# A change to a kernel

A Trainium2 kernel in raw Bass. Each change is traced through the code before it is run; then its result is given, and at the end why.

## The inputs

The reference program's inputs, by name, type and shape:

~~~text
x: float32 [64, 64, 1024]
itok_B_78_3631: int32 [64]
itok_B_0_7: int32 [64]
itok_B_2182_4065: int32 [64]
_lenS: int32 [64]
L0_cond_log_dt: float32 [64]
L0_cond_C: float32 [64, 64, 2]
L0_cond_log_A_real: float32 [64, 64]
L0_cond_A_imag: float32 [64, 64]
L0_cond_D: float32 [64]
L1_cond_W_sess: float32 [8, 64, 128]
L1_cond_b_sess: float32 [8, 128]
L1_cond_W2: float32 [128, 64]
L1_cond_b2: float32 [64]
~~~

## The kernel

This version passes the check below.

~~~python
import math
from contextlib import ExitStack
import concourse.bass as bass
from concourse import mybir
F32 = mybir.dt.float32
F32R = mybir.dt.float32r
I32 = mybir.dt.int32
F16 = mybir.dt.float16
ALU = mybir.AluOpType
ACT = mybir.ActivationFunctionType
B, C, T = 64, 64, 1024
N = 64
HID, SESS = 128, 8
P = 128
HALF = T // 2
CH = T // P
DUOS = CH // 2
SPLIT = CH - 3
RAD = 32
KPAD = T + P
QUAD = 4
ROUNDS = C // QUAD
AHEAD = 2
GROUP = 8
BODIES = C // GROUP
PAIRS = C // 2
PG = GROUP // 2
STEPS = 2 * PAIRS
LEAD = 3
MAGIC = 1.5 * 2.0 ** 23
TURN = 6.283185
INV_TURN = 1.0 / (2.0 * math.pi)
LN2_HI = 0.693359375
LN2_LO = math.log(2.0) - LN2_HI
def need(eng, sem, value):
    if isinstance(value, int) and value <= 0:
        return
    eng.wait_ge(sem, value)
def build_program(nc, x, len1, sid, len2, chans, log_dt, cc, log_a, a_imag, dskip, w_sess, b_sess, w2, b2, out):
    kr = nc.dram_tensor("kr", (C, KPAD), F32, kind="Internal").ap()
    xcd = nc.dram_tensor("xcd", (B, C, T), F32, kind="Internal").ap()
    wsd = nc.dram_tensor("wsd", (SESS, C, 2, HID), F32, kind="Internal").ap()
    xc_rows = xcd.rearrange("b c t -> (b c) t")
    out_rows = out.rearrange("b c t -> (b c) t")
    toeplitz = bass.AP(kr.tensor, 0, [[KPAD, C], [1, P], [1, T]])
    def chunk_rows(rows, q, h, g):
        view = bass.AP(rows.tensor, 0, [[2 * T, PAIRS], [T, 2], [P, 2], [C * T, B], [2 * P, DUOS], [1, P]])
        return view[bass.ds(q, 1), h, g ^ h].rearrange("q b m t -> (q b) m t")
    ctx = ExitStack()
    with ctx:
        def sb(name, shape, dt=F32):
            return ctx.enter_context(nc.sbuf_tensor(name, shape, dt))
        def sem(name):
            return ctx.enter_context(nc.semaphore(name))
        ident = sb("ident", [P, P])
        row_t = sb("row_t", [P, T], F16)
        len1_i = sb("len1_i", [P, 1], I32)
        duo_t = sb("duo_t", [P, DUOS, P], F16)
        limit = sb("limit", [P, 2])
        sids = sb("sids", [1, B], I32)
        cols = sb("cols", [P, PAIRS, 4])
        w2_s = sb("w2_s", [HID, C])
        b2_col = sb("b2_col", [P, 1])
        ones = sb("ones", [P, P])
        duo_i = sb("duo_i", [P, DUOS, P], I32)
        chan_i = sb("chan_i", [P, 1], I32)
        chan_of = sb("chan_of", [P, 1])
        ints = sb("ints", [P, 3, B], I32)
        ints_f = sb("ints_f", [P, 3, B])
        sess_i = sb("sess_i", [SESS, 1], I32)
        sess_of = sb("sess_of", [SESS, 1])
        onehot = sb("onehot", [SESS, B])
        bs = sb("bs", [SESS, HID])
        la = sb("la", [C, N])
        ai = sb("ai", [C, N])
        ccs = sb("ccs", [C, N, 2])
        ld = sb("ld", [C, 1])
        power = sb("power", [C, 1], I32)
        tiny = sb("tiny", [C, 4])
        dt_c = sb("dt_c", [C, 1])
        small = sb("small", [C, 18, N])
        stack = sb("stack", [C, 4, P])
        zrow = sb("zrow", [C, P])
        exps_i = sb("exps_i", [P, 2, RAD], I32)
        exps = sb("exps", [P, 2, RAD])
        par = sb("par", [P, 4, C])
        phase = sb("phase", [P, 4])
        mag = sb("mag", [P, 2, C, RAD])
        turns = sb("turns", [P, 2, QUAD, RAD])
        nearest = sb("nearest", [P, 3, QUAD, RAD])
        wave = sb("wave", [P, 3, QUAD, RAD])
        e1 = sb("e1", [P, QUAD, RAD])
        e2 = sb("e2", [P, QUAD, RAD])
        dplace = sb("dplace", [P, ROUNDS, RAD])
        krow = sb("krow", [P, RAD])
        xin = sb("xin", [P, PG, 2, DUOS, P])
        wf = sb("wf", [P, GROUP, T])
        wh = sb("wh", [P, 4, T], F32R)
        wl = sb("wl", [P, 4, T], F32R)
        xh = sb("xh", [P, 2, 2, CH * B], F32R)
        xl = sb("xl", [P, 2, 2, CH * B], F32R)
        xf = sb("xf", [P, 2, 2, CH * B])
        yst = sb("yst", [P, 2, 2, DUOS, P])
        xc = sb("xc", [P, PG, T])
        xch = sb("xch", [P, 4, HALF], F32R)
        xcl = sb("xcl", [P, 4, HALF], F32R)
        hid = sb("hid", [P, 2, 2, HALF])
        tmask = sb("tmask", [P, 2, HALF], F16)
        z = sb("z", [P, 2, T])
        cols_p = sb("cols_p", [P, PG, 4])
        wb = sb("wb", [P, PG, 2, 2, HID], F32R)
        row_i = xc[:, PG - 1, :].bitcast(I32)
        ws = xc[0:C, 0, :].rearrange("c (s n) -> c s n", n=HID)
        ws_parts = xc[0:C, 1:3, :].bitcast(F32R).rearrange("c v (s n) -> c s v n", n=HID)
        ps_t = ctx.enter_context(nc.psum_tensor("ps_t", [P, 2, 512], F32))
        ps_y = ctx.enter_context(nc.psum_tensor("ps_y", [P, 4, 512], F32))
        ps_k = ctx.enter_context(nc.psum_tensor("ps_k", [P, 2, 512], F32))
        ps_o = ps_t
        ps_h = ps_y[:].rearrange("p (s b) t -> p s b t", b=2)
        in_ld = sem("in_ld")
        in_la = sem("in_la")
        in_ai = sem("in_ai")
        in_len1 = sem("in_len1")
        in_ints = sem("in_ints")
        in_sids = sem("in_sids")
        in_late = sem("in_late")
        in_d = sem("in_d")
        ident_done = sem("ident_done")
        iota_done = sem("iota_done")
        exps_done = sem("exps_done")
        d_zero = sem("d_zero")
        chain = sem("chain")
        abs_done = sem("abs_done")
        red_half = sem("red_half")
        sin_half = sem("sin_half")
        stack_done = sem("stack_done")
        par_t = sem("par_t")
        par_done = sem("par_done")
        mag_arg = [sem(f"mag_arg{n}") for n in range(2)]
        mag_done = sem("mag_done")
        maker = sem("maker")
        wave_arg = sem("wave_arg")
        wave_done = sem("wave_done")
        sum_done = sem("sum_done")
        e_done = sem("e_done")
        k_done = sem("k_done")
        krow_done = sem("krow_done")
        k_pad = sem("k_pad")
        k_stored = sem("k_stored")
        onehot_done = sem("onehot_done")
        bias_mm = sem("bias_mm")
        limit_done = sem("limit_done")
        tables_done = sem("tables_done")
        x_loaded = [sem(f"x_loaded{n}") for n in range(PG)]
        w_loaded = [sem(f"w_loaded{n}") for n in range(PG)]
        w_first = sem("w_first")
        first_rows = sem("first_rows")
        next_rows = sem("next_rows")
        late_rows = sem("late_rows")
        xt_done = sem("xt_done")
        xh_done = sem("xh_done")
        xl_done = sem("xl_done")
        wh_done = sem("wh_done")
        wl_done = sem("wl_done")
        conv_done = sem("conv_done")
        y_done = sem("y_done")
        x_added = sem("x_added")
        last_added = sem("last_added")
        y_last = sem("y_last")
        y_stored = [sem(f"y_stored{n}") for n in range(2)]
        xc_loaded = [sem(f"xc_loaded{n}") for n in range(PG)]
        wb_loaded = [sem(f"wb_loaded{n}") for n in range(PG)]
        wb_zero = sem("wb_zero")
        in_ws = sem("in_ws")
        ws_upper = sem("ws_upper")
        ws_done = sem("ws_done")
        ws_stored = sem("ws_stored")
        cols_done = sem("cols_done")
        xch_done = sem("xch_done")
        xcl_done = sem("xcl_done")
        mm1_done = sem("mm1_done")
        hid_done = sem("hid_done")
        mm2_done = sem("mm2_done")
        tmask_done = sem("tmask_done")
        z_done = sem("z_done")
        out_done = sem("out_done")
        last_out = sem("last_out")
        stored = [sem(f"stored{n}") for n in range(2)]
        block = ctx.enter_context(nc.Block())
        def bodies_of(eng, body):
            body(0)
            with eng.Fori(1, BODIES - 1) as i:
                body(i)
            body(BODIES - 1)
        def steps_of(eng, step):
            for k in range(GROUP - LEAD, GROUP):
                step(-1, k)
            for k in range(GROUP):
                step(0, k)
            with eng.Fori(1, BODIES - 1) as i:
                for k in range(GROUP):
                    step(i, k)
            for k in range(GROUP):
                step(BODIES - 1, k)
        def makes(i):
            return not isinstance(i, int) or i < BODIES - 1
        def pair_exists(i, k):
            return not isinstance(i, int) or PG * i + k < PAIRS
        def exists(i, k):
            return not isinstance(i, int) or 0 <= GROUP * i + k < STEPS
        MAKER = 5
        def angles(eng, own_engine, j):
            TT, TS = own_engine.tensor_tensor, own_engine.tensor_scalar
            own = par[:, 0, bass.ds(j * QUAD, QUAD)]
            need(eng, e_done, j * 1)
            TT(turns[:], own.unsqueeze(1).unsqueeze(3).to_broadcast([P, 2, QUAD, RAD]),
               exps[:].unsqueeze(2).to_broadcast([P, 2, QUAD, RAD]), ALU.mult).then_inc(maker, 1)
            eng.wait_ge(maker, j * MAKER + 1)
            TS(nearest[:, 0:2], turns[:], phase[:, 0:1], MAGIC, ALU.add, ALU.add).then_inc(maker, 1)
            TS(nearest[:, 2], turns[:, 1], phase[:, 1:2], MAGIC, ALU.add, ALU.add).then_inc(maker, 1)
        first_channels, other_channels = slice(0, AHEAD * QUAD), slice(AHEAD * QUAD, C)
        def decay_arguments(own_engine, n):
            own = (first_channels, other_channels)[n]
            count = own.stop - own.start
            own_engine.tensor_tensor(
                mag[:, :, own, :], par[:, 1, own].unsqueeze(1).unsqueeze(3).to_broadcast([P, 2, count, RAD]),
                exps[:].unsqueeze(2).to_broadcast([P, 2, count, RAD]), ALU.mult).then_inc(mag_arg[n], 1)
        @block.sync
        def _(sp):
            sp.dma_start(ld[:], log_dt.rearrange("(h a) -> h a", a=1)).then_inc(in_ld, 16)
            sp.dma_start(la[:], log_a).then_inc(in_la, 16)
            def load_w(i, k):
                if k % 2 == 0:
                    sp.wait_ge(k_stored, i * 32 + (16 * (k // 2) + 16))
                src = toeplitz[bass.ds(i * GROUP + 2 * k, 2)].rearrange("h s c -> s h c")
                sp.dma_start(wf[:, 2 * (k % PG):2 * (k % PG) + 2, :], src).then_inc(w_loaded[k % PG], 16)
            def store_kernels(j):
                sp.wait_ge(krow_done, j + 1)
                sp.dma_start(kr[bass.ds(j * QUAD, QUAD), 0:T].rearrange("h (a b) -> h a b", b=RAD),
                             krow[:]).then_inc(k_stored, 16)
            def store_channel(i, k, h):
                last = isinstance(i, int) and i == BODIES - 1 and k == PG - 1
                if last and h == 1:
                    sp.wait_ge(last_added, 1)
                else:
                    sp.wait_ge(x_added, i * GROUP + (2 * k + h + 1))
                for g in range(2):
                    sp.dma_start(chunk_rows(xcd, i * PG + k, h, g), yst[g * B:(g + 1) * B, k % 2, h]
                                 ).then_inc(y_last if last else y_stored[k % 2], 16)
            def store_y(i, k):
                for h in range(2):
                    store_channel(i, k, h)
            def load_weights(i, k):
                for b in range(2):
                    s = sp.value_load(sids[0:1, bass.ds(i * GROUP + (2 * k + b), 1)], min_val=0, max_val=SESS - 1)
                    sp.dma_start(wb[b * C:(b + 1) * C, k % PG, b, :, :].bitcast(F32),
                                 wsd[bass.ds(s, 1)].rearrange("s c v n -> (s c) v n")).then_inc(wb_loaded[k % PG], 16)
            def load_first_x(k):
                for h in range(2):
                    for g in range(2):
                        sp.dma_start(xin[g * B:(g + 1) * B, k, h], chunk_rows(x, k, h, g)).then_inc(x_loaded[k], 16)
            load_first_x(0)
            sp.wait_ge(d_zero, 1)
            for q in range(QUAD):
                sp.dma_start(dplace[RAD * (q + 1) - 1:RAD * (q + 1), :, RAD - 1:RAD],
                             bass.AP(dskip.tensor, q, [[C, 1], [QUAD, ROUNDS], [1, 1]]),
                             allow_slow_non_contiguous=True).then_inc(in_d, 16)
            sp.dma_start(kr[:, T:KPAD], zrow[:]).then_inc(k_pad, 16)
            sp.dma_start(len1_i[:], bass.AP(len1.tensor, 0, [[0, 2], [1, B], [1, 1]])).then_inc(in_len1, 16)
            load_first_x(1)
            sp.wait_ge(k_pad, 16)
            store_kernels(0)
            sp.wait_ge(k_stored, 16)
            sp.dma_start(wf[:, 0, :], toeplitz[0]).then_inc(w_first, 16)
            sp.dma_start(wf[:, 1, :], toeplitz[1]).then_inc(w_loaded[0], 16)
            load_w(0, 1)
            store_kernels(1)
            load_first_x(2)
            for n, v in enumerate((len2, chans, sid)):
                sp.dma_start(ints[:, n, :], bass.AP(v.tensor, 0, [[0, P], [1, B]])).then_inc(in_ints, 16)
            sp.dma_start(sids[:], sid.rearrange("(a b) -> a b", a=1)).then_inc(in_sids, 16)
            sp.dma_start(bs[:], b_sess).then_inc(in_late, 16)
            sp.dma_start(w2_s[:], w2).then_inc(in_late, 16)
            sp.dma_start(b2_col[:], bass.AP(b2.tensor, 0, [[0, 2], [1, C], [1, 1]])).then_inc(in_late, 16)
            sp.dma_start(ws, w_sess.rearrange("s c n -> c s n")).then_inc(in_ws, 16)
            def body1(i):
                for k in range(PG):
                    if isinstance(i, int) and i == 0 and k == PG - 1:
                        sp.wait_ge(ws_done, 1)
                        for v in range(2):
                            sp.dma_start(wsd[:, :, v, :].rearrange("s c n -> c s n"), ws_parts[:, :, v, :].bitcast(F32)
                                         ).then_inc(ws_stored, 16)
                        sp.wait_ge(in_sids, 16)
                    if isinstance(i, int) and i == BODIES - 1 and k == PG - 2:
                        sp.wait_ge(ws_stored, 32)
                        for n in range(PG):
                            load_weights(0, n)
                    if pair_exists(i, k + 2):
                        load_w(i, k + 2)
                    if not (isinstance(i, int) and (i == 0 and k == 0 or i == BODIES - 1 and k == PG - 1)):
                        store_y(i - (k == 0), (k - 1) % PG)
                    if k % 2 == 1 and makes(i):
                        store_kernels(i * 2 + (k // 2 + AHEAD))
            bodies_of(sp, body1)
            store_y(BODIES - 1, PG - 2)
            xc_pairs = xc_rows.rearrange("(q b c) t -> b c q t", b=2, c=C)
            def load_rows(b, channels, pairs, done):
                sp.dma_start(xc[b * C + channels.start:b * C + channels.stop, pairs, :], xc_pairs[b, channels, pairs, :]
                             ).then_inc(done, 16)
            last_two = slice(C - 2, C)
            store_y(BODIES - 1, PG - 1)
            sp.wait_ge(y_stored[0], 64 * (PAIRS // 2))
            sp.wait_ge(y_stored[1], 64 * (PAIRS // 2 - 1))
            for b in range(2):
                load_rows(b, slice(0, C - 2), slice(0, 1), first_rows)
            sp.wait_ge(y_last, 64)
            for b in range(2):
                load_rows(b, last_two, slice(0, PG - 1), late_rows)
            for b in range(2):
                load_rows(b, slice(0, C - 2), slice(1, PG - 1), next_rows)
            def load_pair(i, k):
                need(sp, out_done, i * GROUP + (2 * (k - PG) + 2))
                sp.dma_start(xc[:, k % PG, :], xc_rows[bass.ds(i * (PG * P) + k * P, P), :]
                             ).then_inc(xc_loaded[k % PG], 16)
            def store_pair(i, k):
                sp.wait_ge(out_done, i * GROUP + (2 * k + 2))
                sp.dma_start(out_rows[bass.ds(i * (PG * P) + k * P, P), :], z[:, k % 2, :]
                             ).then_inc(stored[k % 2], 16)
            load_pair(0, PG - 1)
            def body2(i):
                for k in range(PG):
                    if pair_exists(i, k + PG):
                        load_pair(i, k + PG)
                    if pair_exists(i, k + 1):
                        store_pair(i, k)
                    if pair_exists(i, k + PG):
                        load_weights(i, k + PG)
            bodies_of(sp, body2)
            for n in range(2):
                sp.wait_ge(out_done if n == 0 else last_out, STEPS - 1 if n == 0 else 1)
                half = slice(n * HALF, (n + 1) * HALF)
                sp.dma_start(out_rows[(PAIRS - 1) * P:PAIRS * P, half], z[:, 1, half]).then_inc(stored[1 - n], 16)
            sp.wait_ge(stored[0], 16 * (PAIRS // 2 + 1))
            sp.wait_ge(stored[1], 16 * (PAIRS // 2))
        @block.gpsimd
        def _(pool):
            nc.gpsimd.memset(dplace[:], 0.0)
            nc.gpsimd.memset(zrow[:], 0.0).then_inc(d_zero, 1)
            nc.gpsimd.memset(ones[:], 1.0).then_inc(ident_done, 1)
            pool.wait_ge(ident_done, 1)
            nc.gpsimd.affine_select(out=ident[:], in_=ones[:], compare_op=ALU.is_equal, fill=0.0, base=0,
                                    pattern=[[-1, P]], channel_multiplier=1).then_inc(ident_done, 1)
            nc.gpsimd.iota(exps_i[:, 0, :], pattern=[[-1, RAD]], base=RAD - 1, channel_multiplier=0).then_inc(iota_done, 1)
            nc.gpsimd.iota(exps_i[:, 1, :], pattern=[[-RAD, RAD]], base=RAD * (RAD - 1),
                           channel_multiplier=0).then_inc(iota_done, 1)
            nc.gpsimd.iota(duo_i[:], pattern=[[2 * P, DUOS], [1, P]], base=0, channel_multiplier=0).then_inc(iota_done, 1)
            nc.gpsimd.iota(row_i, pattern=[[1, T]], base=0, channel_multiplier=0).then_inc(iota_done, 1)
            for n in range(2):
                pool.wait_ge(iota_done, 4 + n)
                nc.gpsimd.iota(chan_i[n * C:(n + 1) * C, :], pattern=[[0, 1]], base=0,
                               channel_multiplier=1).then_inc(iota_done, 1)
            pool.wait_ge(iota_done, 6)
            nc.gpsimd.iota(sess_i[:], pattern=[[0, 1]], base=0, channel_multiplier=1).then_inc(iota_done, 1)
            pool.wait_ge(iota_done, 2)
            nc.gpsimd.tensor_copy(exps[:], exps_i[:]).then_inc(exps_done, 1)
            pool.wait_ge(exps_done, 1)
            pool.wait_ge(par_done, 1)
            pool.wait_ge(chain, 1)
            angles(pool, nc.gpsimd, 0)
            decay_arguments(nc.gpsimd, 1)
            pool.wait_ge(mag_arg[1], 1)
            for b in range(2):
                nc.gpsimd.memset(wb[(1 - b) * C:(2 - b) * C, :, b, :, :].bitcast(F32), 0.0).then_inc(wb_zero, 1)
                pool.wait_ge(wb_zero, b + 1)
            def body1(i):
                for k in range(GROUP):
                    if isinstance(i, int) and i == BODIES - 1 and k == GROUP - 1:
                        break
                    pool.wait_ge(y_done, i * GROUP + (k + 1))
                    own = yst[:, (k // 2) % 2, k % 2]
                    nc.gpsimd.tensor_tensor(own, own, xin[:, k // 2, k % 2], ALU.add
                                            ).then_inc(x_added, 1)
            bodies_of(pool, body1)
            def body2(i):
                for k in range(GROUP):
                    if isinstance(i, int) and i == BODIES - 1 and k == GROUP - 1:
                        break
                    pool.wait_ge(z_done, i * GROUP + (k + 1))
                    half = slice((k % 2) * HALF, (k % 2 + 1) * HALF)
                    nc.gpsimd.tensor_tensor(z[:, (k // 2) % 2, half], z[:, (k // 2) % 2, half],
                                            xc[:, k // 2, half], ALU.add).then_inc(out_done, 1)
            bodies_of(pool, body2)
        @block.scalar
        def _(act):
            def load_x(i, k):
                need(act, x_added, i * GROUP + 2 * (k - PG + 1))
                for h in range(2):
                    for g in range(2):
                        act.dma_start(xin[g * B:(g + 1) * B, k % PG, h], chunk_rows(x, i * PG + k, h, g)
                                     ).then_inc(x_loaded[k % PG], 16)
            act.dma_start(ai[:], a_imag).then_inc(in_ai, 16)
            act.dma_start(ccs[:], cc).then_inc(in_ai, 16)
            act.wait_ge(in_la, 16)
            nc.scalar.activation(small[:, 0, :], la[:], ACT.Exp).then_inc(abs_done, 1)
            act.wait_ge(red_half, 1)
            nc.scalar.activation(small[:, 5, :], small[:, 1, :], ACT.Tanh, scale=0.5).then_inc(sin_half, 1)
            nc.scalar.activation(small[:, 6:8, :], small[:, 3:5, :], ACT.Sin, scale=TURN).then_inc(sin_half, 1)
            def waves(j):
                act.wait_ge(wave_arg, j * 2 + 1)
                nc.scalar.activation(wave[:, 0:2], wave[:, 0:2], ACT.Sin, scale=-TURN, bias=phase[:, 2:3]
                                     ).then_inc(wave_done, 1)
                act.wait_ge(wave_arg, j * 2 + 2)
                nc.scalar.activation(wave[:, 2], wave[:, 2], ACT.Sin, scale=-TURN, bias=phase[:, 3:4]
                                     ).then_inc(wave_done, 1)
            def decays(n):
                own = (first_channels, other_channels)[n]
                act.wait_ge(mag_arg[n], 1)
                nc.scalar.activation(mag[:, :, own, :], mag[:, :, own, :], ACT.Exp).then_inc(mag_done, 1)
            def split_x(i, k):
                act.wait_ge(xt_done, i * PG + (k + 1))
                need(act, conv_done, i * GROUP + (2 * k - 2))
                nc.scalar.copy(xf[:, k % 2], ps_t[:])
                nc.scalar.copy(xh[:, k % 2], ps_t[:]).then_inc(xh_done, 1)
            act.wait_ge(par_t, 1)
            nc.scalar.copy(par[:, 0:2], ps_k[:, 1, 0:2 * C].rearrange("p (q h) -> p q h", q=2)).then_inc(par_done, 1)
            decays(0)
            waves(0)
            split_x(0, 0)
            waves(1)
            def split_w(i, k):
                if isinstance(i, int) and i == 0 and k == 0:
                    act.wait_ge(w_first, 16)
                else:
                    act.wait_ge(w_loaded[(k // 2) % PG], i * 16 + (16 * (k // GROUP) + 16))
                need(act, conv_done, i * GROUP + (k // 2 * 2 - 2))
                nc.scalar.copy(wh[:, k % 4, P:], wf[:, k % GROUP, P:]).then_inc(wh_done, 1)
            for h in range(2):
                split_w(0, h)
            decays(1)
            def body1(i):
                for k in range(PG):
                    if pair_exists(i, k + 2) and not (isinstance(i, int) and i == 0 and k == 0):
                        load_x(i, k + 2)
                    if pair_exists(i, k + 1):
                        split_x(i, k + 1)
                        split_w(i, 2 * (k + 1))
                        if k % 2 == 0 and makes(i):
                            waves(i * 2 + (k // 2 + AHEAD))
                        split_w(i, 2 * (k + 1) + 1)
            bodies_of(act, body1)
            def step(i, k):
                if exists(i, k + 1):
                    n = (k + 1) % 2
                    act.wait_ge(mm1_done, i * GROUP + (k + 2))
                    need(act, mm2_done, i * GROUP + k)
                    for b in range(2):
                        nc.scalar.activation(hid[:, n, b, :], ps_h[:, n, b, :], ACT.Gelu,
                                             bias=cols_p[:, ((k + 1) // 2) % PG, b:b + 1]).then_inc(hid_done, 1)
                if exists(i, k + LEAD):
                    kk = k + LEAD
                    if kk % 2 == 0 and isinstance(i, int) and GROUP * i + kk < GROUP - 2:
                        act.wait_ge(first_rows if GROUP * i + kk == 0 else next_rows, 32)
                        act.wait_ge(late_rows, 32)
                    elif kk % 2 == 0:
                        uncounted = 16 * ((kk // 2) % PG < PG - 1)
                        act.wait_ge(xc_loaded[(kk // 2) % PG], i * 16 + (16 * (kk // GROUP) + 16 - uncounted))
                    act.wait_ge(cols_done, i * PG + (kk // 2 + 1))
                    need(act, mm1_done, i * GROUP + (kk - 3))
                    half = slice((kk % 2) * HALF, (kk % 2 + 1) * HALF)
                    nc.scalar.activation(xch[:, kk % 4, :], xc[:, (kk // 2) % PG, half], ACT.Copy,
                                         scale=cols_p[:, (kk // 2) % PG, 2:3]).then_inc(xch_done, 1)
            steps_of(act, step)
        @block.vector
        def _(dve):
            steps = [0]
            def link(ins):
                steps[0] += 1
                ins.then_inc(chain, 1)
                dve.wait_ge(chain, steps[0])
            for n, v in enumerate((0.25, 0.0)):
                part = slice(n * N, (n + 1) * N)
                nc.vector.memset(phase[part, 0:1], v)
                nc.vector.memset(phase[part, 1:2], v + 0.25)
                nc.vector.memset(phase[part, 2:3], v * TURN)
                last = nc.vector.memset(phase[part, 3:4], (v + 0.25) * TURN)
            link(last)
            s = [small[:, n, :] for n in range(18)]
            c_re, c_im = ccs[:, :, 0], ccs[:, :, 1]
            TT, TS, STT = nc.vector.tensor_tensor, nc.vector.tensor_scalar, nc.vector.scalar_tensor_tensor
            def reduce(j):
                dve.wait_ge(maker, j * MAKER + 2)
                STT(wave[:, 0:2], nearest[:, 0:2], MAGIC, turns[:], ALU.subtract, ALU.subtract).then_inc(wave_arg, 1)
                dve.wait_ge(maker, j * MAKER + 3)
                STT(wave[:, 2], nearest[:, 2], MAGIC, turns[:, 1], ALU.subtract, ALU.subtract).then_inc(wave_arg, 1)
            whole, rem, poly = tiny[:, 0:1], tiny[:, 1:2], tiny[:, 2:3]
            dve.wait_ge(in_ld, 16)
            link(TS(whole, ld[:], 1.0 / math.log(2.0), MAGIC, ALU.mult, ALU.add))
            link(TS(whole, whole, -MAGIC, -126.0, ALU.add, ALU.max))
            link(STT(rem, whole, -LN2_HI, ld[:], ALU.mult, ALU.add))
            link(STT(rem, whole, -LN2_LO, rem, ALU.mult, ALU.add))
            TS(power[:], whole, 127.0, 2.0 ** 23, ALU.add, ALU.mult)
            link(TS(poly, rem, 1.0 / math.factorial(7), None, ALU.mult))
            for n in range(6, 0, -1):
                link(STT(poly, poly, 1.0 / math.factorial(n), rem, ALU.add, ALU.mult))
            link(STT(dt_c[:], poly, 1.0, power[:].bitcast(F32), ALU.add, ALU.mult))
            dve.wait_ge(in_ai, 32)
            dve.wait_ge(abs_done, 1)
            TS(s[1], s[0], dt_c[:], -1.0, ALU.mult, ALU.mult)
            link(TS(s[2], ai[:], dt_c[:], INV_TURN, ALU.mult, ALU.mult))
            TS(s[8], s[2], 0.5, MAGIC, ALU.mult, ALU.add)
            link(TS(s[10], s[2], 0.5, 0.25, ALU.mult, ALU.add))
            TS(s[9], s[10], MAGIC, -MAGIC, ALU.add, ALU.add)
            link(TS(s[8], s[8], -MAGIC, None, ALU.add))
            STT(s[3], s[2], 0.5, s[8], ALU.mult, ALU.subtract)
            TT(s[4], s[10], s[9], ALU.subtract).then_inc(red_half, 1)
            for n in range(2):
                part = slice(n * N, (n + 1) * N)
                nc.vector.tensor_copy(stack[:, 0, part], s[2])
                nc.vector.tensor_copy(stack[:, 1, part], s[1]).then_inc(stack_done, 1)
            TT(s[11], s[0], s[0], ALU.mult)
            TT(s[12], ai[:], ai[:], ALU.mult)
            TT(s[13], c_re, s[0], ALU.mult)
            TT(s[14], c_im, ai[:], ALU.mult)
            TT(s[15], c_re, ai[:], ALU.mult)
            link(TT(s[16], c_im, s[0], ALU.mult))
            TT(s[11], s[11], s[12], ALU.add)
            TT(s[14], s[14], s[13], ALU.subtract)
            link(TT(s[15], s[15], s[16], ALU.add))
            nc.vector.reciprocal(s[11], s[11])
            dve.wait_ge(sin_half, 1)
            link(TS(s[12], s[5], -1.0, 1.0, ALU.mult, ALU.add))
            nc.vector.reciprocal(s[12], s[12])
            STT(s[17], s[14], 2.0, s[11], ALU.mult, ALU.mult)
            link(STT(s[10], s[15], -2.0, s[11], ALU.mult, ALU.mult))
            link(STT(s[13], s[5], 2.0, s[12], ALU.mult, ALU.mult))
            dve.wait_ge(exps_done, 1)
            dve.wait_ge(par_done, 1)
            decay_arguments(nc.vector, 0)
            dve.wait_ge(sin_half, 2)
            STT(s[14], s[6], 2.0, s[6], ALU.mult, ALU.mult)
            link(STT(s[15], s[6], 2.0, s[7], ALU.mult, ALU.mult))
            STT(s[8], s[13], 1.0, s[14], ALU.add, ALU.mult)
            link(STT(s[16], s[13], 1.0, s[15], ALU.add, ALU.mult))
            link(TT(s[12], s[13], s[8], ALU.subtract))
            TT(s[3], s[17], s[12], ALU.mult)
            TT(s[4], s[10], s[16], ALU.mult)
            TT(s[5], s[17], s[16], ALU.mult)
            link(TT(s[6], s[10], s[12], ALU.mult))
            TT(stack[:, 2, 0:N], s[3], s[4], ALU.subtract)
            TT(stack[:, 2, N:P], s[4], s[3], ALU.subtract)
            TT(stack[:, 3, 0:N], s[5], s[6], ALU.add).then_inc(stack_done, 1)
            STT(stack[:, 3, N:P], s[5], -1.0, s[6], ALU.mult, ALU.subtract).then_inc(stack_done, 1)
            reduce(0)
            dve.wait_ge(par_t, 2)
            nc.vector.tensor_copy(par[:, 2:4], ps_k[:, 1, 2 * C:4 * C].rearrange("p (q h) -> p q h", q=2)
                                  ).then_inc(par_done, 1)
            dve.wait_ge(par_done, 2)
            def factors(j):
                hs = bass.ds(j * QUAD, QUAD)
                dve.wait_ge(wave_done, j * 2 + 2)
                need(dve, k_done, j * 1)
                for n in (1, 2):
                    TT(wave[:, n], wave[:, n], par[:, n + 1, hs].unsqueeze(2).to_broadcast([P, QUAD, RAD]), ALU.mult
                       ).then_inc(maker, 1)
                TT(e1[:], wave[:, 0], mag[:, 0, hs, :], ALU.mult)
                dve.wait_ge(maker, j * MAKER + 5)
                TT(wave[:, 1], wave[:, 1], wave[:, 2], ALU.add).then_inc(sum_done, 1)
                dve.wait_ge(sum_done, j + 1)
                TT(e2[:], wave[:, 1], mag[:, 1, hs, :], ALU.mult).then_inc(e_done, 1)
            def finish_kernels(j):
                dve.wait_ge(k_done, j + 1)
                need(dve, k_stored, j * 16)
                TT(krow[:], ps_k[:, 0, 0:RAD], dplace[:, bass.ds(j, 1), :].rearrange("p j b -> p (j b)"), ALU.add
                   ).then_inc(krow_done, 1)
            def split_x(i, k):
                dve.wait_ge(xh_done, i * PG + (k + 1))
                nc.vector.tensor_tensor(xl[:, k % 2], ps_t[:], xh[:, k % 2], ALU.subtract).then_inc(xl_done, 1)
            dve.wait_ge(mag_done, 1)
            factors(0)
            dve.wait_ge(in_d, 64)
            finish_kernels(0)
            dve.wait_ge(exps_done, 1)
            angles(dve, nc.vector, 1)
            reduce(1)
            split_x(0, 0)
            factors(1)
            finish_kernels(1)
            dve.wait_ge(in_len1, 16)
            nc.vector.tensor_copy(duo_t[:], duo_i[:])
            for n in range(2):
                for g in range(2):
                    TS(limit[g * B:(g + 1) * B, n:n + 1], len1_i[g * B:(g + 1) * B, :], -float(P * (g != n)), None,
                       ALU.add).then_inc(limit_done, 1)
            def tables():
                dve.wait_ge(in_ints, 48)
                nc.vector.tensor_copy(row_t[:], row_i)
                nc.vector.tensor_copy(chan_of[:], chan_i[:])
                nc.vector.tensor_copy(sess_of[:], sess_i[:])
                link(nc.vector.tensor_copy(ints_f[:], ints[:]))
                TS(onehot[:], ints_f[0:SESS, 2, :], sess_of[:], None, ALU.is_equal).then_inc(onehot_done, 1)
                for n in range(2):
                    part = slice(n * C, (n + 1) * C)
                    own = ints_f[part].rearrange("p v (q b) -> p v q b", b=2)
                    nc.vector.tensor_copy(cols[part, :, 3], own[:, 0, :, n])
                    last = TS(cols[part, :, 2], own[:, 1, :, n], chan_of[part, :], None, ALU.is_gt)
                link(last)
            def split_w(i, k):
                dve.wait_ge(wh_done, i * GROUP + (k + 1))
                nc.vector.tensor_tensor(wl[:, k % 4, P:], wf[:, k % GROUP, P:], wh[:, k % 4, P:],
                                        ALU.subtract).then_inc(wl_done, 1)
            def keep_y(i, k):
                need(dve, y_stored[(k // 2) % 2], i * 128 + 64 * (k // 4))
                nc.vector.scalar_tensor_tensor(
                    yst[:, (k // 2) % 2, k % 2].rearrange("p m t -> p (m t)"), duo_t[:].rearrange("p m t -> p (m t)"),
                    limit[:, k % 2:k % 2 + 1], ps_y[:, k % 4, ::-1],
                    ALU.is_lt, ALU.mult).then_inc(y_done, 1)
            def keep_pair(i, k):
                for h in range(2):
                    dve.wait_ge(conv_done, i * GROUP + (2 * k + h + 1))
                    keep_y(i, 2 * k + h)
            for h in range(2):
                split_w(0, h)
            dve.wait_ge(limit_done, 4)
            def body1(i):
                for k in range(PG):
                    j = i * 2 + (k // 2 + AHEAD)
                    if k % 2 == 0 and makes(i):
                        angles(dve, nc.vector, j)
                        reduce(j)
                    if pair_exists(i, k + 1):
                        split_x(i, k + 1)
                    if pair_exists(i, k + 1):
                        split_w(i, 2 * (k + 1))
                    if k % 2 == 0 and makes(i):
                        if isinstance(i, int) and i == 0 and k == 0:
                            dve.wait_ge(mag_done, 2)
                        factors(j)
                    if k % 2 == 1 and makes(i):
                        finish_kernels(j)
                    if pair_exists(i, k + 1):
                        split_w(i, 2 * (k + 1) + 1)
                    keep_pair(i, k)
                    if isinstance(i, int) and i == 0 and k == 0:
                        tables()
                    if isinstance(i, int) and i == 0 and k == 2:
                        dve.wait_ge(bias_mm, 1)
                        nc.vector.tensor_copy(cols[:, :, 0:2], ps_k[:, 1, 0:B].rearrange("p (q b) -> p q b", b=2)
                                              ).then_inc(tables_done, 1)
                        dve.wait_ge(in_ws, 16)
                        nc.vector.tensor_copy(ws_parts[:, :, 0, :], ws).then_inc(ws_upper, 1)
                        dve.wait_ge(ws_upper, 1)
                        nc.vector.tensor_tensor(ws_parts[:, :, 1, :], ws, ws_parts[:, :, 0, :], ALU.subtract
                                                ).then_inc(ws_done, 1)
            bodies_of(dve, body1)
            dve.wait_ge(y_done, C)
            TT(yst[:, 1, 1], yst[:, 1, 1], xin[:, PG - 1, 1], ALU.add).then_inc(last_added, 1)
            def pair_columns(i, k):
                nc.vector.tensor_copy(cols_p[:, k % PG, :], cols[:, bass.ds(i * PG + k, 1), :].rearrange("p q v -> p (q v)")
                                      ).then_inc(cols_done, 1)
            def step(i, k):
                kk = k + LEAD
                if exists(i, k):
                    hf, m = k % 2, (k // 2) % 2
                    half = slice(hf * HALF, (hf + 1) * HALF)
                    dve.wait_ge(mm2_done, i * GROUP + (k + 1))
                    dve.wait_ge(tmask_done, i * GROUP + (k + 1))
                    if hf == 0:
                        need(dve, stored[m], i * 32 + 16 * (k // 4))
                    nc.vector.scalar_tensor_tensor(z[:, m, half], ps_o[:, hf, :], b2_col[:], tmask[:, hf, :],
                                                   ALU.add, ALU.mult).then_inc(z_done, 1)
                if exists(i, kk):
                    m = (kk // 2) % PG
                    dve.wait_ge(xch_done, i * GROUP + (kk + 1))
                    nc.vector.scalar_tensor_tensor(xcl[:, kk % 4, :], xc[:, m, (kk % 2) * HALF:(kk % 2 + 1) * HALF],
                                                   cols_p[:, m, 2:3], xch[:, kk % 4, :], ALU.mult, ALU.subtract
                                                   ).then_inc(xcl_done, 1)
                if exists(i, k + 4) and k % 2 == 0:
                    pair_columns(i, k // 2 + 2)
                if exists(i, k + 1):
                    n = (k + 1) % 2
                    need(dve, z_done, i * GROUP + k)
                    nc.vector.tensor_scalar(tmask[:, n, :], row_t[:, n * HALF:(n + 1) * HALF],
                                            cols_p[:, ((k + 1) // 2) % PG, 3:4], None, ALU.is_lt).then_inc(tmask_done, 1)
            dve.wait_ge(in_late, 48)
            dve.wait_ge(tables_done, 1)
            pair_columns(0, 0)
            dve.wait_ge(cols_done, 1)
            steps_of(dve, step)
            dve.wait_ge(z_done, STEPS)
            TT(z[:, 1, HALF:], z[:, 1, HALF:], xc[:, PG - 1, HALF:], ALU.add).then_inc(last_out, 1)
        @block.tensor
        def _(pe):
            def transpose_x(i, k):
                need(pe, xl_done, i * PG + k)
                pe.wait_ge(x_loaded[k % PG], i * 64 + (64 * (k // PG) + 64))
                for h in range(2):
                    for m in range(DUOS):
                        to = m if h == 0 else DUOS - 1 - m
                        last = nc.tensor.transpose(ps_t[:, h, to * P:(to + 1) * P], xin[:, k % PG, h, m, :], ident[:])
                last.then_inc(xt_done, 1)
            def kernels(j):
                pe.wait_ge(e_done, j + 1)
                need(pe, krow_done, j * 1)
                for q in range(QUAD):
                    last = nc.tensor.matmul(ps_k[RAD * q:RAD * (q + 1), 0, 0:RAD], e2[:, q, :], e1[:, q, :],
                                            start=True, stop=True)
                last.then_inc(k_done, 1)
            pe.wait_ge(ident_done, 2)
            transpose_x(0, 0)
            for n in range(2):
                pe.wait_ge(stack_done, 2 * n + 2)
                if n == 1:
                    pe.wait_ge(par_done, 1)
                for q in (2 * n, 2 * n + 1):
                    last = nc.tensor.transpose(ps_k[:, 1, q * C:(q + 1) * C], stack[:, q, :], ident[0:C, 0:C])
                last.then_inc(par_t, 1)
            kernels(0)
            kernels(1)
            pe.wait_ge(xl_done, 1)
            for _ in range(5):
                nc.tensor.matmul(ps_y[:, 3, :], ident[:], xf[:, 0, 0, :], start=True, stop=True)
            def conv(i, k):
                xs = k % 2
                pe.wait_ge(xl_done, i * PG + (k + 1))
                need(pe, y_done, i * GROUP + (2 * k - 2))
                def lags(w, n, c, duos):
                    own = w[:, n, :].rearrange("p (m v t) -> p m v t", v=2, t=P)
                    return own[:, (c + 1) // 2:(c + 1) // 2 + duos, (c + 1) % 2, :]
                def duo_product(h, c):
                    duos = (CH - c) // 2
                    dst = ps_y[:, 2 * (k % 2) + h, 0:duos * P].rearrange("p (m t) -> p m t", t=P)
                    cols = slice(c * B, (c + 2) * B) if h == 0 else slice((CH - 2 - c) * B, (CH - c) * B)
                    if c >= SPLIT:
                        return nc.tensor.matmul(dst, xf[:, xs, h, cols], lags(wf, 2 * k + h, c, duos),
                                                start=False, stop=(c == CH - 2))
                    for t, (w, v) in enumerate(((wh, xh), (wl, xh), (wh, xl))):
                        last = nc.tensor.matmul(dst, v[:, xs, h, cols], lags(w, (2 * k + h) % 4, c, duos),
                                                start=(c == 0 and t == 0), stop=False)
                    return last
                for h in range(2):
                    pe.wait_ge(wl_done, i * GROUP + (2 * k + h + 1))
                    duo_product(h, 0)
                for h in range(2):
                    first = slice(0, B) if h == 0 else slice((CH - 1) * B, CH * B)
                    nc.tensor.matmul(
                        ps_y[(1 - h) * B:(2 - h) * B, 2 * (k % 2) + h, :].rearrange("p (m t) -> p m t", t=P),
                        xf[:, xs, h, first], lags(wf, 2 * k + h, -1, DUOS), start=False, stop=False)
                for h in range(2):
                    for c in range(1, CH - 1):
                        last = duo_product(h, c)
                    last.then_inc(conv_done, 1)
            def body1(i):
                for k in range(PG):
                    if pair_exists(i, k + 1):
                        transpose_x(i, k + 1)
                    if k % 2 == 1 and makes(i):
                        kernels(i * 2 + (k // 2 + AHEAD))
                    conv(i, k)
                    if isinstance(i, int) and i == 0 and k == 1:
                        pe.wait_ge(onehot_done, 1)
                        pe.wait_ge(in_late, 48)
                        nc.tensor.matmul(ps_k[:, 1, 0:B], bs[:], onehot[:], start=True, stop=True).then_inc(bias_mm, 1)
            bodies_of(pe, body1)
            for _ in range(8):
                nc.tensor.matmul(ps_k[:, 0, :], ident[:], xf[:, 0, 0, :], start=True, stop=True)
            pe.wait_ge(xl_done, PAIRS)
            pe.wait_ge(y_done, C)
            pe.wait_ge(wb_zero, 2)
            def step(i, k):
                if exists(i, k):
                    hf = k % 2
                    pe.wait_ge(hid_done, i * (2 * GROUP) + (2 * k + 2))
                    need(pe, z_done, i * GROUP + (k - 1))
                    for b in range(2):
                        last = nc.tensor.matmul(ps_o[b * C:(b + 1) * C, hf, :], w2_s[:], hid[:, hf, b, :],
                                                start=True, stop=True)
                    last.then_inc(mm2_done, 1)
                if exists(i, k + 2):
                    kk = k + 2
                    hf, m, xs = kk % 2, (kk // 2) % PG, kk % 4
                    pe.wait_ge(xcl_done, i * GROUP + (kk + 1))
                    if hf == 0:
                        pe.wait_ge(wb_loaded[m], i * 32 + (32 * (kk // GROUP) + 32))
                    for b in range(2):
                        for t, (part, v) in enumerate(((0, xch), (0, xcl), (1, xch))):
                            last = nc.tensor.matmul(ps_h[:, hf, b, :], wb[:, m, b, part, :], v[:, xs, :],
                                                    start=(t == 0), stop=(t == 2))
                    last.then_inc(mm1_done, 1)
            steps_of(pe, step)
_INS = ["x", "itok_B_78_3631", "itok_B_0_7", "itok_B_2182_4065", "_lenS", "L0_cond_log_dt", "L0_cond_C",
        "L0_cond_log_A_real", "L0_cond_A_imag", "L0_cond_D", "L1_cond_W_sess", "L1_cond_b_sess", "L1_cond_W2",
        "L1_cond_b2"]
def kernel(**inputs):
    import numpy as np
    import concourse.bacc as bacc
    from concourse.bass_utils import run_bass_kernel_spmd
    nc = bacc.Bacc("TRN2", target_bir_lowering=False, num_devices=1, dynamic_dma_scratch_size=8192)
    arrays, args = {}, []
    for name in _INS:
        a = np.ascontiguousarray(inputs[name])
        arrays[f"in_{name}"] = a
        args.append(nc.dram_tensor(f"in_{name}", a.shape, mybir.dt.from_np(a.dtype), kind="ExternalInput").ap())
    args.append(nc.dram_tensor("out_0", (B, C, T), F32, kind="ExternalOutput").ap())
    x, len1, sid, len2, chans, log_dt, cc, log_a, a_imag, dskip, w_sess, b_sess, w2, b2, out = args
    build_program(nc, x, len1, sid, len2, chans, log_dt, cc, log_a, a_imag, dskip, w_sess, b_sess, w2, b2, out)
    r = run_bass_kernel_spmd(nc, [arrays], core_ids=[0])
    return r.results[0]["out_0"]
~~~

## The check

Each version is built for the chip and then run in the instruction-level simulator with its race detector on. The run must end, and the outputs must be finite and agree with the reference within bounds. A version can fail by a data race, a semaphore race, a deadlock, NaN or inf, wrong values, a read of memory that it has not written, or a refusal by the build. The simulator fills memory that was never written with NaN and refuses most reads of bytes that still belong to an earlier tile. The race detector takes semaphore waits and drains, with what follows from them, as order. Queue order serves between TensorE's matmuls and transposes, except in the row-tile case below; on another engine it does not order a compute instruction's write after an earlier compute instruction's read, whatever the distance. It also counts as data races, when nothing orders them, two engines on one PSUM bank and 32-partition quadrant, reads included; two matmuls from different row tiles of one tiling mode into one bank and quadrant; and two Pool instructions in which different Q7 cores both read or both write the same 16 partitions, the cores being counted from each operand's start partition. A wait on an engine's compute instruction covers its earlier compute instructions. Most reads of SBUF or PSUM bytes last written under another tensor's name are refused, padding included.

## Change 1, to the kernel above

~~~diff
--- before.py
+++ after.py
@@ -219,8 +219,9 @@
             TS(nearest[:, 0:2], turns[:], phase[:, 0:1], MAGIC, ALU.add, ALU.add).then_inc(maker, 1)
             TS(nearest[:, 2], turns[:, 1], phase[:, 1:2], MAGIC, ALU.add, ALU.add).then_inc(maker, 1)
         first_channels, other_channels = slice(0, AHEAD * QUAD), slice(AHEAD * QUAD, C)
-        def decay_arguments(own_engine, n):
-            own = (first_channels, other_channels)[n]
+        PIECE = AHEAD * QUAD
+        PIECES = C // PIECE - 1
+        def decay_arguments(own_engine, n, own):
             count = own.stop - own.start
             own_engine.tensor_tensor(
                 mag[:, :, own, :], par[:, 1, own].unsqueeze(1).unsqueeze(3).to_broadcast([P, 2, count, RAD]),
@@ -367,8 +368,10 @@
             pool.wait_ge(par_done, 1)
             pool.wait_ge(chain, 1)
             angles(pool, nc.gpsimd, 0)
-            decay_arguments(nc.gpsimd, 1)
-            pool.wait_ge(mag_arg[1], 1)
+            pool.wait_ge(krow_done, 1)
+            for n in range(1, PIECES + 1):
+                decay_arguments(nc.gpsimd, 1, slice(n * PIECE, (n + 1) * PIECE))
+            pool.wait_ge(mag_arg[1], PIECES)
             for b in range(2):
                 nc.gpsimd.memset(wb[(1 - b) * C:(2 - b) * C, :, b, :, :].bitcast(F32), 0.0).then_inc(wb_zero, 1)
                 pool.wait_ge(wb_zero, b + 1)
@@ -414,7 +417,7 @@
                                      ).then_inc(wave_done, 1)
             def decays(n):
                 own = (first_channels, other_channels)[n]
-                act.wait_ge(mag_arg[n], 1)
+                act.wait_ge(mag_arg[n], (1, PIECES)[n])
                 nc.scalar.activation(mag[:, :, own, :], mag[:, :, own, :], ACT.Exp).then_inc(mag_done, 1)
             def split_x(i, k):
                 act.wait_ge(xt_done, i * PG + (k + 1))
@@ -535,7 +538,7 @@
             link(STT(s[13], s[5], 2.0, s[12], ALU.mult, ALU.mult))
             dve.wait_ge(exps_done, 1)
             dve.wait_ge(par_done, 1)
-            decay_arguments(nc.vector, 0)
+            decay_arguments(nc.vector, 0, first_channels)
             dve.wait_ge(sin_half, 2)
             STT(s[14], s[6], 2.0, s[6], ALU.mult, ALU.mult)
             link(STT(s[15], s[6], 2.0, s[7], ALU.mult, ALU.mult))
@@ -716,8 +719,8 @@
                 last.then_inc(par_t, 1)
             kernels(0)
             kernels(1)
-            pe.wait_ge(xl_done, 1)
-            for _ in range(5):
+            transpose_x(0, 1)
+            for _ in range(3):
                 nc.tensor.matmul(ps_y[:, 3, :], ident[:], xf[:, 0, 0, :], start=True, stop=True)
             def conv(i, k):
                 xs = k % 2
@@ -741,17 +744,20 @@
                     pe.wait_ge(wl_done, i * GROUP + (2 * k + h + 1))
                     duo_product(h, 0)
                 for h in range(2):
+                    for c in range(1, SPLIT):
+                        duo_product(h, c)
+                for h in range(2):
                     first = slice(0, B) if h == 0 else slice((CH - 1) * B, CH * B)
                     nc.tensor.matmul(
                         ps_y[(1 - h) * B:(2 - h) * B, 2 * (k % 2) + h, :].rearrange("p (m t) -> p m t", t=P),
                         xf[:, xs, h, first], lags(wf, 2 * k + h, -1, DUOS), start=False, stop=False)
                 for h in range(2):
-                    for c in range(1, CH - 1):
+                    for c in range(SPLIT, CH - 1):
                         last = duo_product(h, c)
                     last.then_inc(conv_done, 1)
             def body1(i):
                 for k in range(PG):
-                    if pair_exists(i, k + 1):
+                    if pair_exists(i, k + 1) and not (isinstance(i, int) and i == 0 and k == 0):
                         transpose_x(i, k + 1)
                     if k % 2 == 1 and makes(i):
                         kernels(i * 2 + (k // 2 + AHEAD))
~~~

### Trace

1. The diff, hunk by hunk.
   - `decay_arguments` takes its channel slice as an argument. `PIECE` = 2*4 = 8 and `PIECES` = 64//8 - 1 = 7.
   - Pool: one call on channels 8:64 becomes `pool.wait_ge(krow_done, 1)`, seven calls into `mag`, and a wait for `mag_arg[1]` at 7.
   - ACT: `decays(1)` waits for 7 where it waited for 1.
   - DVE: `decay_arguments(nc.vector, 0, first_channels)`, the same slice 0:8.
   - PE prologue: `pe.wait_ge(xl_done, 1)` is replaced by `transpose_x(0, 1)`, which writes `ps_t` and increments `xt_done`. Filler matmuls into `ps_y[:, 3]` go from 5 to 3.
   - PE `conv`: lags c = 1..4 move ahead of the half-width lag -1 matmuls; lags 5 and 6 stay after them.
   - PE `body1(0)`, k=0: the transpose is skipped.

2. Coverage of `mag`. The slices `n * PIECE` for n = 1..7 are 8:16, 16:24, ..., 56:64. With 0:8 on DVE they tile all 64 channels once. `decays(1)` reads and rewrites 8:64 in place. The seven increments come from one engine and the only awaited value is 7, so no partial count releases ACT. A wait on the seventh covers the earlier pieces.

3. Could two Pool pieces meet on different Q7 cores? Each piece's output and inputs start at partition 0 and span 128 partitions, so core k handles partitions 16k..16k+15 in every piece. The written bytes are disjoint and the shared inputs `par[:, 1]` and `exps` are read by the same core. `exps` was written on Pool before `pool.wait_ge(exps_done, 1)`, and `par[:, 0:2]` by ACT before `pool.wait_ge(par_done, 1)`. The later DVE write is `par[:, 2:4]`, other bytes. The operands are SBUF with the same four-dimensional form as before, only count 8 where it was 56, and GpSimd touches no PSUM here.

4. Does the new Pool wait on `krow_done` close a cycle? `krow_done` reaches 1 in `finish_kernels(0)` on DVE. That needs `k_done` 1 from PE `kernels(0)`, hence `e_done` 1 from `factors(0)`, hence `wave_done` 2 and `mag_done` 1.
   - `mag_done` 1 comes from `decays(0)`, fed by DVE's own `mag_arg[0]`.
   - `wave_done` comes from `waves(0)`, fed by `reduce(0)`, which waits for `maker` 2 and 3. Those are increments of `angles(pool, nc.gpsimd, 0)`, issued before the new wait.
   - `in_d` 64 needs `d_zero`, set near the top of Pool's stream.
   
   Nothing in that chain waits for a Pool instruction behind the wait.

5. Who waits for the delayed Pool work? ACT in `decays(1)`, after `split_w(0, 0)` and `split_w(0, 1)`. Those need `w_first` and `w_loaded[0]`, which SP issues after `k_stored` 16, itself after `krow_done` 1. DVE waits for `mag_done` 2 only in `body1(0)`, k=0, before `factors(2)`. `finish_kernels(0)` and `finish_kernels(1)` precede it on DVE, and `factors(0)` and `factors(1)` read only `mag` channels 0:4 and 4:8, inside the first slice. Pool reaches its pieces with only `krow_done` outstanding, so everything advances.

6. Is the removed `pe.wait_ge(xl_done, 1)` still present in effect? `transpose_x(0, 1)` starts with `need(pe, xl_done, i * PG + k)` = 1, so the same value is waited for. `xl_done` 1 is the DVE subtraction that read `ps_t`; it waited for `xh_done` 1, the second of ACT's two copies, and a wait on an ACT instruction covers the earlier `xf` copy. Every reader of `ps_t` is therefore finished before the new transposes write it, and `xf[:, 0]` is written before the fillers read it. The PSUM bank pairing is covered too: the TensorE writes do not overlap those ACT or DVE reads.

7. Can the early transpose hang? It waits for `x_loaded[1]` at 64. SP issues `load_first_x(1)`, four DMAs of 16, before `sp.wait_ge(k_pad, 16)` and before `store_kernels(0)`. `xl_done` 1 is also available: DVE runs `split_x(0, 0)` before `factors(1)`, and PE has already passed `kernels(1)`, which needs `e_done` 2.

8. Count of `xt_done`. The prologue gives 1 and then 2. In `body1(0)`, k=0 is skipped by `not (isinstance(i, int) and i == 0 and k == 0)`; k=1 transposes pair 2 and gives 3. In the loop trips `i` is not an int, so k=0 transposes pair i*4+1 as before. In the last body `pair_exists` drops only pair 32. The total is 32, and pair p is always increment p+1. ACT's `split_x(0, 1)` waits for 2 and copies into `xf[:, 1]` and `xh[:, 1]`, not the slot the fillers read.

9. The fillers write bank 3 of `ps_y`, first used by `conv(0, 1)` with h=1, whose c=0, t=0 matmul has `start=True`. The three results are discarded. `xf[:, 0]` is next rewritten by `split_x(0, 2)`, which waits for `conv_done` 2, an increment of later PE instructions, so the fillers' reads are covered.

10. Does the new `conv` order break accumulation? For c=0, `duos` = 4, so the output is 512 columns by 128 partitions: the whole bank and all four quadrants. The Trainium skill's PSUM page says a first-flag matmul clears the bits of the bank over the quadrants written, then sets those of its outputs. After c=0 every element is set, and all later matmuls have `start=False`, so they add in any order. The lag -1 product covers 64 partitions by 512 columns, all set. `stop` remains on c=6, still last in its bank. Only fp32 rounding order changes.

11. Are operands ready for the moved lags? Both `wl_done` waits, 2k+1 and 2k+2, come in the first h loop, ahead of c = 1..4. Each implies `wh_done` and hence the `wf` load. `xl_done` at i*PG+k+1 covers `xh`, `xl` and `xf`. `SPLIT` = 5, so `range(1, SPLIT)` takes the F32R branch for 1..4 and `range(SPLIT, CH - 1)` takes the `xf`/`wf` branch for 5 and 6: all six lags once per h, and `last` is assigned before `last.then_inc`.

12. Does `conv_done` for h=0 still mean bank h=0 is finished? Its increment sits on c=6 of h=0; all other h=0 matmuls, lag -1 included, precede it on TensorE, whose matmuls complete in program order. What follows writes only the h=1 bank, so `keep_y` on the first bank meets no TensorE write. All lag -1 matmuls contract over 128 rows, so no different row tiles arise.

13. Buffer reuse behind `conv`: `split_w` and `split_x` for pair p wait for `conv_done` 2p-2, which covers pair p-2 entirely. `xin` slot 1 is refilled for pair 5 only after `x_added` of pair 1, which follows its convolution and so the earlier transpose.

14. Weighing: no fault was met. The riskiest new access is the early write of `ps_t` in `transpose_x(0, 1)`, closed by `need(pe, xl_done, i * PG + k)` with value 1. The new Pool wait is acyclic, since `angles(pool, nc.gpsimd, 0)` precedes it. The forecast is a pass.

Verdict before the run: it passes the check (chance of passing: 93 in 100).

### Result

The version passed the check. It also gave the right result on a Trainium2 chip.

## Why change 1 passed

A near version failed with a data race:

~~~text
RaceCondition: Serialization hazard (Pool instruction with Q7 core 4 writing SBUF partitions 64-79 then Pool instruction with Q7 core 0 writing SBUF partitions 64-79): the earlier instruction is Pool instruction #27 and engine Pool is only synchronized with Pool instructions through #20 when the current instruction issues; two Q7 cores both reading, or both writing, the same 16 SBUF partitions at the same time can corrupt data and hang the Pool engine (seen on trn2 hardware). Make the Pool engine wait for the earlier instruction's completion before it issues the current one.
Earlier instruction:
[cut]
~~~

From that version to this one:

~~~diff
--- before.py
+++ after.py
@@ -372,4 +372,5 @@
             for n in range(1, PIECES + 1):
                 decay_arguments(nc.gpsimd, 1, slice(n * PIECE, (n + 1) * PIECE))
+            pool.wait_ge(mag_arg[1], PIECES)
             for b in range(2):
                 nc.gpsimd.memset(wb[(1 - b) * C:(2 - b) * C, :, b, :, :].bitcast(F32), 0.0).then_inc(wb_zero, 1)
~~~

The place most exposed is on Pool, where the seven `decay_arguments` pieces meet the first `memset` of `wb`. Each piece writes `mag` from partition 0 over 128 partitions, so core 4 writes partitions 64-79. With b=0 the memset output is `wb[(1 - b) * C:(2 - b) * C, ...]`, partitions 64 to 127. Cores are counted from the operand's start, so there core 0 writes 64-79. The bytes differ, but two cores would write the same 16 partitions.

`pool.wait_ge(mag_arg[1], PIECES)` makes Pool wait for all seven increments before the memset issues. The rule comes from the check and the message. The Trainium skill's GPSIMD page supports the base: consecutive Pool instructions are not a barrier between cores.

The near version lacks exactly that line. Its message names core 4, then core 0, both writing partitions 64-79, with Pool synchronized only through #20 and the earlier instruction #27. The gap of seven fits the seven pieces. #20 is likely the last instruction of `angles`, covered through `krow_done`; #27 is likely the seventh piece, and the later instruction likely the b=0 memset. ACT's own wait for `PIECES` does not hold Pool back.

The trace in hindsight. The outcome was reached without closing the deciding risk. Step 3 asks only "Could two Pool pieces meet on different Q7 cores?"; its answer is right for the pieces, but the memset starting at partition 64 is never set beside them. Step 1 merely lists the wait and step 2 uses the count of 7 only for ACT.

Step 14 is false where it says "The riskiest new access is the early write of `ps_t`": the near run fails at Pool's piece-to-memset boundary, closed by `pool.wait_ge(mag_arg[1], PIECES)`.

The recounted numbers hold: seven pieces, 32 increments of `xt_done`, `conv_done` 2p-2. The result settles the doubts on the `krow_done` cycle, the early transpose and the reordered lags. No step rested on a left-out line.

To carry over. When one Pool instruction is split into several or moved, compare the last piece with the next Pool instruction by start partition. If different cores then write the same 16 partitions, check for a Pool wait on the completion of every piece, even where the bytes differ.
